# A change to a kernel

A Trainium2 kernel in raw Bass. Each change is traced through the code before it is run; then its result is given, and at the end why.

## The inputs

From the reference program:

~~~python
kernel_name = 'mk_sandwich_d1_jaxref_r4_043234'
_drawn_inputs = setup_inputs
def setup_inputs(seed: int=0):
    np.random.seed(seed)
    _w = jnp.asarray
    def _L0_attn_setup():
        import jax, jax.numpy as jnp
        import numpy as np
        D_MODEL = 256
        N_HEADS = 32
        HEAD_DIM = D_MODEL // N_HEADS
        EPS = 1e-05
        key = jax.random.key(seed)
        ks = jax.random.split(key, 6)
        B, S = (2, 512)
        scale = 1.0 / np.sqrt(D_MODEL)
        return {'x': jax.random.normal(ks[0], (B, S, D_MODEL), dtype=jnp.float32), 'Wqkv_w': jax.random.normal(ks[1], (3 * D_MODEL, D_MODEL), dtype=jnp.float32) * scale, 'Wqkv_b': jax.random.normal(ks[2], (3 * D_MODEL,), dtype=jnp.float32) * 0.01, 'gn_w': jnp.ones((D_MODEL,), dtype=jnp.float32), 'gn_b': jnp.zeros((D_MODEL,), dtype=jnp.float32), 'out_w': jax.random.normal(ks[3], (D_MODEL, D_MODEL), dtype=jnp.float32) * scale, 'out_b': jax.random.normal(ks[4], (D_MODEL,), dtype=jnp.float32) * 0.01}
    _L0_attn_in = _L0_attn_setup()
    def _L0_ffn_setup():
        import jax, jax.numpy as jnp
        import numpy as np
        TOP_K = 2
        def _ffn(x, gw, uw, dw):
            return jax.nn.silu(x @ gw.T) * (x @ uw.T) @ dw.T
        key = jax.random.key(seed)
        ks = jax.random.split(key, 8)
        w = lambda k, shape: jax.random.normal(k, shape, jnp.float32) * 0.02
        return dict(x=jax.random.normal(ks[0], (4, 512, 256), jnp.float32), gate_w=w(ks[1], (8, 256)), expert_gate=w(ks[2], (8, 704, 256)), expert_up=w(ks[3], (8, 704, 256)), expert_down=w(ks[4], (8, 256, 704)), shared_gate=w(ks[5], (704, 256)), shared_up=w(ks[6], (704, 256)), shared_down=w(ks[7], (256, 704)))
    _L0_ffn_in = _L0_ffn_setup()
    _d = {'L0_attn_x': _L0_attn_in['x'], 'L0_attn_Wqkv_w': _L0_attn_in['Wqkv_w'], 'L0_attn_Wqkv_b': _L0_attn_in['Wqkv_b'], 'L0_attn_gn_w': _L0_attn_in['gn_w'], 'L0_attn_gn_b': _L0_attn_in['gn_b'], 'L0_attn_out_w': _L0_attn_in['out_w'], 'L0_attn_out_b': _L0_attn_in['out_b'], 'L0_ffn_gate_w': _L0_ffn_in['gate_w'], 'L0_ffn_expert_gate': _L0_ffn_in['expert_gate'], 'L0_ffn_expert_up': _L0_ffn_in['expert_up'], 'L0_ffn_expert_down': _L0_ffn_in['expert_down'], 'L0_ffn_shared_gate': _L0_ffn_in['shared_gate'], 'L0_ffn_shared_up': _L0_ffn_in['shared_up'], 'L0_ffn_shared_down': _L0_ffn_in['shared_down']}
    _x0 = _d['L0_attn_x']
    _d['L0_attn_x'] = jax.random.normal(jax.random.fold_in(jax.random.key(seed), 1), (8, 512, 256), dtype=_x0.dtype)
    del _x0
    return _d
def setup_inputs(seed=0):
    import zlib
    import numpy as np
    out = dict(_drawn_inputs(seed))
    spreads = {'L0_attn_gn_w': (1.0, 0.2), 'L0_attn_gn_b': (0.0, 0.1)}
    factors = {}
    for name, (base, spread) in spreads.items():
        noise = np.random.default_rng([zlib.crc32(name.encode()), seed]).standard_normal(out[name].shape)
        drawn = base * np.exp(spread * noise) if base else spread * noise
        out[name] = jnp.asarray(drawn.astype(out[name].dtype))
    for name, factor in factors.items():
        out[name] = (out[name] * factor).astype(out[name].dtype)
    return out
~~~

## The kernel

This version passes the check below. Parts that the changes do not touch are left out, as marked.

~~~python
from contextlib import ExitStack
import concourse.bass as bass
from concourse import mybir
F32 = mybir.dt.float32
F16 = mybir.dt.float16
I32 = mybir.dt.int32
ALU = mybir.AluOpType
ACT = mybir.ActivationFunctionType
AX = mybir.AxisListType
P = 128
B, S, D = 8, 512, 256
HD = 8
TOK = B * S
NT = S // P
KD = D // P
E = 8
F = 704
FC = 6
GU = 2 * F
GJ = GU // P
TW = 256
TT = TW // P
NTILE = 2 * TOK // TW + E - 1
NCOL = NTILE * TT
NTB = TOK // P
EPS = 1e-5
X_SCALE = 2.0 ** 11
# ... lines 28 to 48 stand in the diff
def uses(b):
    first = USES_FIRST if not isinstance(b, int) or b < B - 1 else []
    second = USES_SECOND if not isinstance(b, int) or b >= 0 else []
    return sorted(first + second)
def build(nc, x_in, Wqkv, bqkv, gn_w, gn_b, Wout, bout, gate_w, eg, eu, ed, sg, su, sd, out):
    xf = x_in.rearrange("b s d -> (b s) d")
    of = out.rearrange("b s d -> (b s) d")
    with ExitStack() as ctx:
        def sb(name, cols, dt=F32, parts=P):
            return ctx.enter_context(nc.sbuf_tensor(name, [parts, cols], dt))
        def sem(name):
            return ctx.enter_context(nc.semaphore(name))
        xn2_d = nc.dram_tensor("xn2_d", (TOK, D), F32, kind="Internal").ap()
        x2_d = nc.dram_tensor("x2_d", (TOK, D), F32, kind="Internal").ap()
        acc_d = nc.dram_tensor("acc_d", (TOK + P, D), F32, kind="Internal").ap()
# ... lines 64 to 68 left out
        kv = att[:, 1024:3072].rearrange("p (t c) -> p t c", t=NT)
# ... lines 70 to 72 left out
        xhl = sb("xhl", 2 * KD * S, F16)
        xhl_v = xhl[:, :].rearrange("p (h k s) -> p h k s", h=2, k=KD)
# ... lines 75 to 82 left out
        ysb = sb("ysb", TT * D)
# ... lines 84 to 90 left out
        state = sb("state", KD * P)
        logits = sb("logits", NTB * E)
# ... lines 93 to 113 left out
        stg_gu = wgu[:, E * SLOT_GU:].bitcast(F32).rearrange("p (j d) -> p j d", j=GJ)
        stg_dn = wdn[:, E * SLOT_DN:].bitcast(F32).rearrange("p (t f) -> p t f", t=KD)
# ... lines 116 to 137 left out
        ps = [ctx.enter_context(nc.psum_tensor(f"ps{i}", [P, 512], F32)) for i in range(8)]
# ... lines 139 to 179 left out
        prep_turned = sem("prep_turned")
        prep_hi = sem("prep_hi")
        prep_lo = sem("prep_lo")
# ... lines 183 to 220 left out
        def wait(eng, s, value):
            if not (isinstance(value, int) and value <= 0):
                eng.wait_ge(s, value)
        def slot_gu(slot, h, k, j, n=1):
            return wgu[:, bass.ds(slot * SLOT_GU + ((h * KD + k) * GJ + j) * P, n * P)]
        def slot_dn(slot, c, h):
            return wdn[:, bass.ds(slot * SLOT_DN + (c * 2 + h) * D, D)]
# ... lines 228 to 231 left out
        READ = {LOGIT: (logits_made, 1, 1), STATE: (state_made, 1, 1), GMEAN: (gmean_made, 1, 1), GVAR: (gvar_made, 1, 1)}
        for k, (s1, s2) in enumerate(((xT1a_made, xT2a_made), (xT1b_made, xT2b_made))):
            READ |= {TURN1 + k: (s1, 1, 1), TURN2 + k: (s2, 1, 1), QU + k: (q_made, KD, k + 1), CTX + k: (ctx_made, KD, k + 1), OUT + k: (o_made, 2, k + 1)}
        READ |= {KV_USES[t]: (kv_made, NT, t + 1) for t in range(NT)}
        def y_bank(u, tt):
            return (y_ps, att_ps)[u][tt][:, 0:D]
        def att_bank(n):
            return att_ps[n % 2]
        def bank_ready(pe, b, n):
            here = [m for m in uses(b) if m < n and m % 2 == n % 2]
            if not here and isinstance(b, int) and b < 0:
                return
            rnd, m = (b, here[-1]) if here else (b - 1, [m for m in uses(b - 1) if m % 2 == n % 2][-1])
            s, per, count = READ[m]
            pe.wait_ge(s, (rnd + 1 if m in USES_FIRST else rnd) * per + count)
        def use_done(eng, b, n):
            before = 0 if isinstance(b, int) and b < 0 else len(USES_FIRST) + b * (len(USES_FIRST) + len(USES_SECOND))
# ... lines 249 to 258 stand in the diff
        NG = len(GROUPS)
        block = ctx.enter_context(nc.Block())
        @block.sync
        def _(sp):
            sp.dma_start(att[:, 0:1536].rearrange("p (j d) -> p j d", j=6), Wqkv.rearrange("(j p) d -> p j d", p=P)).then_inc(wqkv_staged, 16)
            sp.dma_start(att[:, 1536:2048].rearrange("p (j d) -> p j d", j=2), Wout.rearrange("(j p) d -> p j d", p=P)).then_inc(wqkv_staged, 16)
            sp.dma_start(att[0:E, 2048:2304], gate_w).then_inc(wqkv_staged, 16)
            sp.dma_start(att[0:2, 2304:2432], bqkv[0:D].rearrange("(k p) -> k p", p=P)).then_inc(wqkv_staged, 16)
            sp.dma_start(att[0:2, 2432:2560], gn_w.rearrange("(k p) -> k p", p=P)).then_inc(wqkv_staged, 16)
            sp.dma_start(att[0:2, 2560:2688], gn_b.rearrange("(k p) -> k p", p=P)).then_inc(wqkv_staged, 16)
            sp.dma_start(kvb, bqkv[D:3 * D].rearrange("(o n) -> o n", o=1).to_broadcast([P, 2 * D])).then_inc(setup_loaded, 16)
            sp.dma_start(outb, bout.rearrange("(o n) -> o n", o=1).to_broadcast([P, D])).then_inc(setup_loaded, 16)
# ... lines 271 to 280 left out
                           ed[bass.ds(e, 1)].rearrange("e d f -> (e d) f"), gu, dn)
            def load_x(b):
                sp.dma_start(xn, xf[bass.ds(b * S, S), :].rearrange("(t p) d -> p t d", p=P)).then_inc(x_loaded, 16)
            def stage_slot(s):
                sp.wait_ge(prep_turned, s * NG)
                load_expert(s - 1, stg_gu, stg_dn)
            def batch(b):
                if not isinstance(b, int) or b > 0:
# ... lines 289 to 294 stand in the diff
                    store_shared(2 * b - 2)
                sp.wait_ge(xn2_made, b + 1)
                sp.dma_start(xn2_d[bass.ds(b * S, S), :].rearrange("(t p) d -> p t d", p=P), xres).then_inc(xn2_stored, 16)
                if not isinstance(b, int) or b < B - 1:
# ... lines 299 to 305 stand in the diff
                sp.wait_ge(y_made, (t + 3) * TT)
                sp.dma_start(acc_d[bass.ds(t * TW, TW), :].rearrange("(t p) d -> p t d", p=P),
                             ysb[:, :].rearrange("p (t d) -> p t d", t=TT)).then_inc(y_stored, 16)
            sp.dma_start(acc_d[TOK:TOK + P, :], xf[0:P, :]).then_inc(setup_loaded, 16)
            sp.wait_ge(setup_turned, 8)
            load_x(0)
# ... lines 312 to 317 stand in the diff
            batch(B - 2)
            batch(B - 1)
            sp.wait_ge(x2_stored, B * 16)
            sp.wait_ge(xn2_stored, B * 16)
            sp.wait_ge(xhl_made, B * KD)
            sp.wait_ge(logits_made, B)
            sp.wait_ge(prep_lo, B * NG)
            load_expert(E - 1, last_gu, last_dn)
            for u in range(2):
# ... lines 327 to 341 left out
        def _(pool):
# ... lines 343 to 348 left out
            g.iota(iota_i, pattern=[[1, P]], base=0, channel_multiplier=0).then_inc(link_p, 1)
            pool.wait_ge(link_p, 6)
            g.affine_select(out=ident[:, :], in_=ident[:, :], compare_op=ALU.not_equal, fill=1.0, base=0,
                            pattern=[[-1, P]], channel_multiplier=1).then_inc(const_made, 1)
            g.affine_select(out=upper[:, :], in_=upper[:, :], compare_op=ALU.is_gt, fill=0.0, base=0,
                            pattern=[[1, P]], channel_multiplier=-1).then_inc(const_made, 1)
            m3 = mask[:, :].rearrange("p (h c) -> p h c", c=HD)
            g.affine_select(out=m3, in_=m3, compare_op=ALU.is_ge, fill=0.0, base=0,
                            pattern=[[-HD, P // HD], [0, HD]], channel_multiplier=1).then_inc(link_p, 1)
            pool.wait_ge(link_p, 7)
            g.affine_select(out=m3, in_=m3, compare_op=ALU.is_ge, fill=0.0, base=HD - 1,
                            pattern=[[HD, P // HD], [0, HD]], channel_multiplier=-1).then_inc(const_made, 1)
            g.tensor_copy(iota[:, :], iota_i).then_inc(const_made, 1)
            g.iota(lohi_i[:, 0:NTB], pattern=[[P, NTB]], base=0, channel_multiplier=1).then_inc(link_p, 1)
            g.iota(posi[:, 0:E], pattern=[[-1, E]], base=E, channel_multiplier=0).then_inc(link_p, 1)
# ... lines 364 to 367 left out
                pool.wait_ge(ve_made[n], b + 1)
                g.tensor_tensor(rstd[n][:, 0:cols], ve[n][:, 0:cols], mhalf[:, 0:cols], ALU.pow).then_inc(rstd_made[n], 1)
            def prep_scale(s):
                pool.wait_ge(max_made, 4 * s + 4)
                passed(pool)
                g.partition_all_reduce(mxa[:, :], mx[:, :], P, bass.bass_isa.ReduceOp.max).then_inc(maxall_made, 1)
            def batch(b):
                for step in steps(b):
# ... lines 376 to 382 stand in the diff
                        root(LNO, b, NT)
                    if step[0] == "x2":
                        root(LN2, b, NT)
            batch(-1)
            batch(0)
            with pool.Fori(1, B - 1) as b:
                batch(b)
            batch(B - 1)
            pool.wait_ge(onehot_ready, 1)
            def remainders(j, h, first):
                if not first:
# ... lines 394 to 396 left out
                if not first:
# ... lines 398 to 407 left out
            prep_scale(B)
            pool.wait_ge(idx_made, 2)
            pool.wait_ge(xn2_stored, B * 16)
            def gather_x(i, r, first):
                if not first:
# ... lines 413 to 420 left out
            def scatter(i, after=True):
# ... lines 422 to 425 left out
                for t in range(TT):
                    g.indirect_dma_start(acc_d, bass.IndirectOffsetOnAxis(ap=idxc[:, 4 + t:5 + t], axis=0), ysb[:, t * D:(t + 1) * D], None,
# ... lines 428 to 445 left out
        def _(act):
# ... lines 447 to 482 left out
            def y_out(t, u, slot, routed=None):
# ... lines 484 to 490 left out
                for tt in range(TT):
                    by = scale_of(slot, 2) if routed is None else yw[:, tt:tt + 1]
                    ins = a.activation(ysb[:, tt * D:(tt + 1) * D], y_bank(u, tt), ACT.Copy, scale=by)
                    ins.then_inc(y_made, 1)
            def ffn_step(kind, n, t0, slot):
                t, c = t0 + n // FC, n % FC
                if kind == "H":
# ... lines 498 to 502 left out
                elif kind == "D" and c == FC - 1:
                    y_out(t, 0, slot)
            def prep(s, n):
                what, k, j, w = GROUPS[n]
                act.wait_ge(prep_turned, s * NG + n + 1)
                act.wait_ge(scale_made, s + 1)
                passed(act)
                src = prep_ps[n % 2]
                if what == "gu":
                    a.activation(slot_gu(s, 0, k, j, w), src[:, 0:w * P], ACT.Copy, scale=pw[:, 4:5]).then_inc(prep_hi, 1)
                else:
                    dst = wdn[:, bass.ds(s * SLOT_DN + j * 2 * D, 4 * D)].rearrange("p (c h d) -> p c h d", c=2, h=2)[:, :, 0, :]
                    a.activation(dst, src[:, :].rearrange("p (c d) -> p c d", c=2), ACT.Copy, scale=pw[:, 5:6]).then_inc(prep_hi, 1)
            def batch(b):
                for step in steps(b):
                    kind = step[0]
                    if kind in "GDH":
                        ffn_step(kind, step[1], 2 * b - 2, 0)
                    if kind == "turn1_out":
                        use_done(act, b, TURN1)
                        a.copy(xT[:, 0, :], att_bank(TURN1)[:, :]).then_inc(xT1a_made, 1)
                    if kind == "q_out":
                        for m in range(KD):
                            use_done(act, b, QU + m)
                            a.activation(qT[:, m, :], att_bank(QU + m)[:, :], ACT.Identity, bias=colv[:, m:m + 1]).then_inc(q_made, 1)
                    if kind == "ctx_out":
                        for m in range(KD):
# ... lines 530 to 535 stand in the diff
                        for t in range(NT):
                            a.activation(orow[:, t, :], orow[:, t, :], ACT.Identity, bias=nmr[:, t:t + 1], scale=rstd[LNO][:, t:t + 1]).then_inc(o_scaled, 1)
                    if kind == "turn2_out":
                        use_done(act, b, TURN2)
                        a.copy(xT[:, 0, :], att_bank(TURN2)[:, :]).then_inc(xT2a_made, 1)
                    if kind == "xhl":
                        act.wait_ge(xT2a_made, b + 1)
                        act.wait_ge(xT2b_made, b + 1)
                        for k in range(KD):
                            if k == 0:
                                wait(act, gu_done, 2 * FC * b)
                            a.activation(xhl_v[:, 0, k, :], xT[:, k, :], ACT.Copy, scale=X_SCALE).then_inc(hi_x_made, 1)
                    if kind == "logits_out":
                        use_done(act, b, LOGIT)
                        a.copy(logits[:, bass.ds(b * NT * E, NT * E)], att_bank(LOGIT)[:, 0:NT * E]).then_inc(logits_made, 1)
            batch(-1)
            batch(0)
            with act.Fori(1, B - 1) as b:
                batch(b)
            batch(B - 1)
            for step in TAIL:
                if step[0] in "GDH":
# ... lines 558 to 563 stand in the diff
            act.wait_ge(eid_made, 1)
            def turned_x(i, r):
                act.wait_ge(xg_turned, i + 1)
                a.activation(xt16[:, r, 0], xg_ps(r), ACT.Copy, scale=X_SCALE).then_inc(xt_hi, 1)
            def routed(i, r, slot, before, turn=True):
                t = 2 * B + i
                gate_up(t, 0, slot)
                if before is not None:
                    hidden_hi(t - 1, 5)
# ... lines 573 to 616 left out
        def _(pe):
# ... lines 618 to 621 left out
            for n in range(8):
                wait(pe, setup_copied, n - 1)
                dst = att_bank(n)
                if n < 6:
                    k, j = n // 3, 2 * (n % 3)
                    for jj in range(2):
                        src = att[:, (j + jj) * D + k * P:(j + jj) * D + (k + 1) * P]
                        ins = te.transpose(dst[:, jj * P:(jj + 1) * P], src, ident[:, :])
                elif n == 6:
                    for k in range(KD):
                        for j in range(2):
                            src = att[:, 1536 + j * D + k * P:1536 + j * D + (k + 1) * P]
                            ins = te.transpose(dst[:, k * D + j * P:k * D + (j + 1) * P], src, ident[:, :])
# ... lines 635 to 669 left out
            def ffn_step(kind, n, t0, b):
                t, c = t0 + n // FC, n % FC
                if kind == "G":
                    u = n // FC
                    gate_up(t, c, 0, lambda h, k: xhl_v[:, h, k, u * TW:(u + 1) * TW], xhl_made, b * KD)
                elif kind == "D":
                    down(t, 0, c, 0)
            def prep(s, n, gu, dn):
# ... lines 678 to 684 stand in the diff
                        ins = te.transpose(dst[:, jj * P:(jj + 1) * P], gu[:, j + jj, k * P:(k + 1) * P], ident[:, :])
                else:
                    for cc in range(w):
                        for t in range(KD):
                            ins = te.transpose(dst[:, cc * D + t * P:cc * D + (t + 1) * P], dn[:, t, (j + cc) * P:(j + cc + 1) * P], ident[:, :])
                ins.then_inc(prep_turned, 1)
            def turn(b, n, rows, made, count):
                pe.wait_ge(made, count)
# ... lines 693 to 697 left out
            def batch(b):
                for step in steps(b):
                    kind = step[0]
                    if kind in "GDH":
                        ffn_step(kind, step[1], 2 * b - 2, b)
                    if kind == "turn1":
                        turn(b, TURN1, xn, xn_made, b + 2)
                    if kind == "q":
                        pe.wait_ge(xT1a_made, b + 2)
                        pe.wait_ge(xT1b_made, b + 2)
                        for m in range(KD):
                            bank_ready(pe, b, QU + m)
                            for k in range(KD):
                                ins = te.matmul(att_bank(QU + m)[:, :], wqkvT[:, k, m * P:(m + 1) * P], xT[:, k, :], start=(k == 0), stop=(k == KD - 1))
                            ins.then_inc(att_done, 1)
                    if kind == "kv":
                        t = step[1]
                        bank_ready(pe, b, KV_USES[t])
                        for k in range(KD):
                            ins = te.matmul(att_bank(KV_USES[t])[:, :], xT[:, k, t * P:(t + 1) * P], wqkvT[:, k, D:3 * D], start=(k == 0), stop=(k == KD - 1))
                        ins.then_inc(att_done, 1)
                    if kind == "state":
                        pe.wait_ge(kv_made, NT * (b + 2))
                        bank_ready(pe, b, STATE)
                        for m in range(KD):
                            for t in range(NT):
                                ins = te.matmul(att_bank(STATE)[:, m * P:(m + 1) * P], kv[:, t, m * P:(m + 1) * P],
                                                kv[:, t, D + m * P:D + (m + 1) * P], start=(t == 0), stop=(t == NT - 1))
                        ins.then_inc(att_done, 1)
                    if kind == "ctx":
                        pe.wait_ge(state_made, b + 1)
                        pe.wait_ge(q_made, KD * (b + 1))
                        for m in range(KD):
                            bank_ready(pe, b, CTX + m)
                            te.matmul(att_bank(CTX + m)[:, :], state[:, m * P:(m + 1) * P], qT[:, m, :], start=True, stop=True).then_inc(att_done, 1)
                    if kind == "group_mean":
                        pe.wait_ge(gstat_made, 2 * b + 1)
                        bank_ready(pe, b, GMEAN)
                        te.matmul(att_bank(GMEAN)[:, 0:4], mask[:, :], gst[:, 0:4], start=True, stop=True).then_inc(att_done, 1)
                    if kind == "group_var":
                        pe.wait_ge(gstat_made, 2 * b + 2)
                        bank_ready(pe, b, GVAR)
                        te.matmul(att_bank(GVAR)[:, 0:2], mask[:, :], gst[:, 8:10], start=True, stop=True).then_inc(att_done, 1)
                    if kind == "out":
                        pe.wait_ge(ctxn_made, KD * (b + 1))
                        for h in range(2):
                            bank_ready(pe, b, OUT + h)
                            for t in (2 * h, 2 * h + 1):
                                for k in range(KD):
                                    ins = te.matmul(att_bank(OUT + h)[:, (t % 2) * D:(t % 2 + 1) * D], qT[:, k, t * P:(t + 1) * P], woT[:, k, :],
# ... lines 748 to 753 stand in the diff
                    if kind == "logits":
                        pe.wait_ge(xT2a_made, b + 1)
                        pe.wait_ge(xT2b_made, b + 1)
                        bank_ready(pe, b, LOGIT)
                        for t in range(NT):
                            for k in range(KD):
                                ins = te.matmul(att_bank(LOGIT)[:, t * E:(t + 1) * E], xT[:, k, t * P:(t + 1) * P], gateT[:, k * E:(k + 1) * E],
                                                start=(k == 0), stop=(k == KD - 1))
                        ins.then_inc(att_done, 1)
            batch(-1)
            batch(0)
            with pe.Fori(1, B - 1) as b:
                batch(b)
            batch(B - 1)
            for step in TAIL:
                kind = step[0]
                if kind in "GDH":
# ... lines 771 to 776 stand in the diff
                    te.matmul(att_ps[0][:, 0:256], upper[:, :], r_m, start=True, stop=True)
                    te.matmul(att_ps[0][:, 256:512], ones[:, :], r_m, start=True, stop=True).then_inc(counted, 1)
                if kind == "route_invert":
                    pe.wait_ge(logits_made, B)
                    def invert(j, h, start, stop):
                        pe.wait_ge(onehot_made, j + 1)
                        pe.wait_ge(onehot_lo_made, j + 1)
                        for m in range(2):
                            ins = te.matmul(att_ps[1][:, 0:160], oh_lo[:, 2 * h + m, :], oh_hi[:, 2 * h + m].rearrange("p a c -> p (a c)"),
# ... lines 786 to 795 left out
            def turn_x(i, r, first):
                pe.wait_ge(xg_loaded[r], 16 * (i + 2 - r))
                if not first:
# ... lines 799 to 803 left out
            def routed(i, r, slot, before, turn=True, later=None):
# ... lines 805 to 818 left out
                down(t, r, 0, slot, 2 if isinstance(i, int) and i == 0 else 1)
                if turn:
                    turn_x(i + 1, 1 - r, isinstance(i, int) and i == 0)
# ... lines 822 to 828 left out
            pe.wait_ge(prep_lo, NSLOT * NG)
# ... lines 830 to 849 left out
        def _(dve):
            v = nc.vector
            dve.sem_inc(h_made, 2)
            dve.sem_inc(lo_made, 2)
            dve.wait_ge(setup_copied, 8)
            dve.wait_ge(setup_loaded, 48)
            dve.wait_ge(const_made, 6)
            L_FIRST, L_SECOND, L_PREP = 2, 9, 5
            links = [0]
            def linked(ins, base):
                ins.then_inc(link_v, 1)
# ... lines 861 to 867 stand in the diff
                linked(ins, base)
                passed(dve)
                for t in range(NT):
                    ins = v.bn_aggr(mv[n][:, 2 * t:2 * t + 2], st6[n][:, 6 * t:6 * t + 6])
                linked(ins, base)
                v.tensor_scalar(ve[n][:, :], mv[n].rearrange("p (t s) -> p t s", s=2)[:, :, 1], EPS, None, ALU.add).then_inc(ve_made[n], 1)
            def normalise(rows, n):
                for t in range(NT):
                    ins = v.tensor_scalar(rows[:, t, :], rows[:, t, :], mv[n][:, 2 * t:2 * t + 1], rstd[n][:, t:t + 1], ALU.subtract, ALU.mult)
# ... lines 877 to 895 left out
            def ffn_step(kind, n, t0, slot):
                if kind == "H":
# ... lines 898 to 902 left out
            def prep_max(s, n, gu, dn):
                dve.wait_ge(stage_loaded, 96 * (s + 1))
                part = gu[:, 4 * n:min(4 * n + 4, GJ), :] if n < 3 else dn
                v.tensor_reduce(mx[:, n:n + 1], part, AX.XY, ALU.max, apply_absolute_value=True).then_inc(max_made, 1)
            def prep_scale(s, base):
                dve.wait_ge(maxall_made, s + 1)
                def l2(ins):
                    linked(ins, base)
                l2(v.tensor_reduce(mxa[:, 0:1], mxa[:, 0:3], AX.X, ALU.max))
                l2(v.tensor_scalar(pw[:, 0:2], mxa[:, 0:4:3], 2.0 ** -30, None, ALU.max))
                l2(v.tensor_scalar(pw[:, 2:4].bitcast(I32), pw[:, 0:2].bitcast(I32), 0x7F800000, None, ALU.bitwise_and))
                l2(v.reciprocal(pw[:, 0:2], pw[:, 2:4]))
                v.tensor_scalar(pw[:, 4:6], pw[:, 0:2], 2.0 ** 14, None, ALU.mult)
                v.tensor_scalar(scale_of(s, 0), pw[:, 2:3], 2.0 ** -14 / X_SCALE, None, ALU.mult)
                v.tensor_scalar(scale_of(s, 1), pw[:, 0:1], 2.0 ** -17 / X_SCALE, None, ALU.mult)
                l2(v.scalar_tensor_tensor(out=pw[:, 6:7], in0=pw[:, 2:3], scalar=pw[:, 2:3], in1=pw[:, 3:4], op0=ALU.mult, op1=ALU.mult))
                v.tensor_scalar(scale_of(s, 2), pw[:, 6:7], 2.0 ** -11, None, ALU.mult).then_inc(scale_made, 1)
            def prep(s, n):
                what, k, j, w = GROUPS[n]
                dve.wait_ge(prep_hi, s * NG + n + 1)
                if what == "gu":
                    v.scalar_tensor_tensor(out=slot_gu(s, 1, k, j, w), in0=prep_ps[n % 2][:, 0:w * P], scalar=pw[:, 4:5],
                                           in1=slot_gu(s, 0, k, j, w), op0=ALU.mult, op1=ALU.subtract).then_inc(prep_lo, 1)
                else:
                    dst = wdn[:, bass.ds(s * SLOT_DN + j * 2 * D, 4 * D)].rearrange("p (c h d) -> p c h d", c=2, h=2)
                    v.scalar_tensor_tensor(out=dst[:, :, 1, :], in0=prep_ps[n % 2][:, :].rearrange("p (c d) -> p c d", c=2), scalar=pw[:, 5:6],
                                           in1=dst[:, :, 0, :], op0=ALU.mult, op1=ALU.subtract).then_inc(prep_lo, 1)
            def batch(b):
                links[0] = 0
                base = link_base(b)
                g3 = gst[:, 0:8].rearrange("p (w m s) -> p w m s", w=2, s=2)
                for step in steps(b):
                    kind = step[0]
                    if kind in "GDH":
                        ffn_step(kind, step[1], 2 * b - 2, 0)
                    if kind == "ln1_stats":
                        dve.wait_ge(x_loaded, 16 * (b + 2))
                        stats(xn, b, LN1, base)
                    if kind == "ln1_apply":
                        dve.wait_ge(rstd_made[LN1], b + 2)
                        normalise(xn, LN1).then_inc(xn_made, 1)
                    if kind == "turn1_out":
                        use_done(dve, b, TURN1 + 1)
                        v.tensor_copy(xT[:, 1, :], att_bank(TURN1 + 1)[:, :]).then_inc(xT1b_made, 1)
                    if kind == "kv_out":
                        t = step[1]
                        use_done(dve, b, KV_USES[t])
                        v.tensor_tensor(kv[:, t, :], att_bank(KV_USES[t])[:, :], kvb, ALU.add).then_inc(kv_made, 1)
                    if kind == "state_out":
                        use_done(dve, b, STATE)
                        for m in range(KD):
# ... lines 954 to 963 stand in the diff
                        for m in range(KD):
                            ins = v.bn_stats(st6[GN][:, 6 * m:6 * m + 6], qT[:, m, :])
                        linked(ins, base)
                        passed(dve)
                        for m in range(KD):
                            ins = v.bn_aggr(gst[:, 2 * m:2 * m + 2], st6[GN][:, 6 * m:6 * m + 6])
                        ins.then_inc(gstat_made, 1)
                    if kind == "group_mean":
                        use_done(dve, b, GMEAN)
                        v.tensor_scalar(gst[:, 4:8], att_bank(GMEAN)[:, 0:4], 1.0 / HD, None, ALU.mult).then_inc(gmean_made, 1)
                        dve.wait_ge(gmean_made, b + 1)
                        linked(v.tensor_tensor(gst[:, 10:12], g3[:, 0, :, 0], g3[:, 1, :, 0], ALU.subtract), base)
                        v.tensor_tensor(gst[:, 8:10], gst[:, 10:12], gst[:, 10:12], ALU.mult).then_inc(gstat_made, 1)
                    if kind == "group_var":
                        use_done(dve, b, GVAR)
                        v.scalar_tensor_tensor(out=gst[:, 12:14], in0=att_bank(GVAR)[:, 0:2], scalar=1.0 / HD, in1=g3[:, 1, :, 1],
# ... lines 980 to 982 left out
                    if kind == "ctx_norm":
                        dve.wait_ge(rstd_made[GN], b + 1)
                        linked(v.tensor_tensor(gst[:, 12:14], rstd[GN][:, 0:KD], colv[:, 2:4], ALU.mult), base)
                        linked(v.tensor_tensor(gst[:, 14:16], g3[:, 1, :, 0], gst[:, 12:14], ALU.mult), base)
                        linked(v.tensor_tensor(gst[:, 10:12], colv[:, 4:6], gst[:, 14:16], ALU.subtract), base)
                        for m in range(KD):
                            v.tensor_scalar(qT[:, m, :], qT[:, m, :], gst[:, 12 + m:13 + m], gst[:, 10 + m:11 + m], ALU.mult, ALU.add).then_inc(ctxn_made, 1)
                    if kind == "out_out":
                        for h in range(2):
                            use_done(dve, b, OUT + h)
                            for t in (2 * h, 2 * h + 1):
                                ins = v.tensor_tensor(orow[:, t, :], att_bank(OUT + h)[:, (t % 2) * D:(t % 2 + 1) * D], outb, ALU.add)
                            ins.then_inc(o_made, 1)
                    if kind == "lno_stats":
                        dve.wait_ge(o_made, 2 * (b + 1))
                        stats(orow, b, LNO, base)
                    if kind == "lno_apply":
# ... lines 1000 to 1002 left out
                    if kind == "x2":
# ... lines 1004 to 1007 left out
                        stats(xres, b, LN2, base)
                    if kind == "ln2_apply":
                        dve.wait_ge(rstd_made[LN2], b + 1)
                        dve.wait_ge(x2_stored, 16 * (b + 1))
                        normalise(xres, LN2).then_inc(xn2_made, 1)
                    if kind == "turn2_out":
                        use_done(dve, b, TURN2 + 1)
                        v.tensor_copy(xT[:, 1, :], att_bank(TURN2 + 1)[:, :]).then_inc(xT2b_made, 1)
                    if kind == "xhl":
                        dve.wait_ge(xT2b_made, b + 1)
                        for k in range(KD):
                            dve.wait_ge(hi_x_made, KD * b + k + 1)
# ... lines 1020 to 1026 stand in the diff
                batch(b)
            batch(B - 1)
            rlinks = [0]
            def rl(ins):
                ins.then_inc(rt_link, 1)
                rlinks[0] += 1
                dve.wait_ge(rt_link, rlinks[0])
            def te8(a):
                return a.rearrange("p (t e) -> p t e", e=E)
            def by_tile(a):
                return a.rearrange("p (t o) -> p t o", o=1).to_broadcast([P, NTB, E])
            rev_b = rev[:, :].rearrange("p (o e) -> p o e", o=1).to_broadcast([P, NTB, E])
            m1, m2, mr, ms = (small[:, 32 * n:32 * n + 32] for n in range(4))
            ends, tiles, tiles_i, base_, n255 = (small[:, 128 + 8 * n:136 + 8 * n] for n in range(5))
            one8 = small[:, 168:176]
            def first_of(dst, top):
                rl(v.tensor_reduce(top, te8(r_p), AX.X, ALU.max))
                rl(v.tensor_tensor(te8(r_x), te8(r_p), by_tile(top), ALU.is_equal))
                rl(v.tensor_tensor(te8(r_x), te8(r_x), rev_b, ALU.mult))
# ... lines 1046 to 1052 stand in the diff
                    ffn_step(kind, step[1], 2 * B - 2, 0)
                if kind == "prep_max":
                    prep_max(B, step[1], last_gu, last_dn)
                if kind == "prep_scale":
# ... lines 1057 to 1062 stand in the diff
                    v.tensor_tensor(te8(r_t), te8(logits[:, :]), by_tile(ms), ALU.subtract).then_inc(diff_made, 1)
                if kind == "route_top1":
                    dve.wait_ge(exp_made, 1)
                    rl(v.tensor_reduce(ms, te8(r_p), AX.X, ALU.add))
                    rl(v.reciprocal(mr, ms))
                    rl(v.tensor_tensor(te8(r_p), te8(r_p), by_tile(mr), ALU.mult))
                    first_of(r_o1, m1)
                if kind == "route_top2":
# ... lines 1071 to 1110 left out
                if kind == "route_invert":
                    def quotients(j, h, first):
                        if not first:
# ... lines 1114 to 1210 left out
def kernel(**inputs):
# ... lines 1212 to 1220 left out
    args.append(nc.dram_tensor("out_x", (B, S, D), F32, kind="ExternalOutput").ap())
# ... lines 1222 to 1224 left out
~~~

## The check

Each version is built for the chip and then run in the instruction-level simulator with its race detector on. The run must end, and the outputs must be finite and agree with the reference within bounds. A version can fail by a data race, a semaphore race, a deadlock, NaN or inf, wrong values, a read of memory that it has not written, or a refusal by the build. The simulator fills memory that was never written with NaN and refuses most reads of bytes that still belong to an earlier tile. The race detector takes semaphore waits and drains, with what follows from them, as order. Queue order serves between TensorE's matmuls and transposes, except in the row-tile case below; on another engine it does not order a compute instruction's write after an earlier compute instruction's read, whatever the distance. It also counts as data races, when nothing orders them, two engines on one PSUM bank and 32-partition quadrant, reads included; two matmuls from different row tiles of one tiling mode into one bank and quadrant; and two Pool instructions in which different Q7 cores both read or both write the same 16 partitions, the cores being counted from each operand's start partition. A wait on an engine's compute instruction covers its earlier compute instructions. Most reads of SBUF or PSUM bytes last written under another tensor's name are refused, padding included.

## Change 1, to the kernel above

~~~diff
--- before.py
+++ after.py
@@ -28,21 +28,21 @@
 SLOT_GU = 2 * KD * GU
 SLOT_DN = FC * 2 * D
 NSLOT = E + 1
-ORDER = [("ln1_stats",), ("G", 0), ("H", 0), ("ctx",), ("ctx_out",), ("G", 1), ("channel_stats",), ("H", 1), ("group_mean",), ("G", 2), ("group_var",),
-         ("D", 0), ("H", 2), ("G", 3), ("D", 1), ("ctx_norm",), ("H", 3), ("out",), ("ln1_apply",), ("out_out",), ("G", 4), ("D", 2), ("H", 4),
-         ("lno_stats",), ("turn1",), ("turn1_out",), ("G", 5), ("D", 3), ("H", 5), ("prep_max", 0), ("q",), ("lno_apply",), ("q_out",),
-         ("G", 6), ("D", 4), ("H", 6), ("x2",), ("prep_max", 1), ("kv", 0), ("kv_out", 0), ("G", 7), ("D", 5), ("H", 7), ("prep_max", 2), ("kv", 1), ("kv_out", 1),
-         ("G", 8), ("D", 6), ("H", 8), ("ln2_apply",), ("prep_max", 3), ("kv", 2), ("kv_out", 2), ("prep_scale",), ("kv", 3), ("kv_out", 3), ("turn2",),
-         ("turn2_out",), ("G", 9), ("D", 7), ("H", 9), ("prep", 0), ("logits",), ("logits_out",), ("state",), ("state_out",), ("prep", 1), ("prep", 2),
-         ("G", 10), ("D", 8), ("H", 10), ("prep", 3), ("prep", 4), ("G", 11), ("D", 9), ("H", 11), ("prep", 5), ("xhl",), ("prep", 6), ("D", 10), ("prep", 7),
-         ("D", 11), ("prep", 8)]
+ORDER = [("ln1_stats",), ("G", 0), ("H", 0), ("ctx",), ("ctx_out",), ("G", 1), ("channel_stats",), ("H", 1), ("prep_end", 4), ("G", 2),
+         ("group_mean",), ("D", 0), ("H", 2), ("group_var",), ("G", 3), ("D", 1), ("H", 3), ("prep_end", 5), ("ctx_norm",), ("G", 4), ("D", 2), ("H", 4),
+         ("ln1_apply",), ("out",), ("out_out",), ("prep_end", 6), ("G", 5), ("D", 3), ("H", 5), ("turn1",), ("turn1_out",), ("lno_stats",),
+         ("prep_end", 7), ("G", 6), ("D", 4), ("H", 6), ("q",), ("lno_apply",), ("q_out",), ("prep_end", 8), ("G", 7), ("D", 5), ("H", 7),
+         ("kv", 0), ("kv_out", 0), ("x2",), ("G", 8), ("D", 6), ("H", 8), ("kv", 1), ("kv_out", 1), ("prep_max", 0), ("kv", 2), ("kv_out", 2),
+         ("G", 9), ("D", 7), ("H", 9), ("prep_max", 1), ("ln2_apply",), ("kv", 3), ("kv_out", 3), ("prep_max", 2), ("G", 10), ("D", 8), ("H", 10),
+         ("turn2",), ("turn2_out",), ("prep_max", 3), ("state",), ("state_out",), ("prep_scale",), ("logits",), ("logits_out",),
+         ("G", 11), ("D", 9), ("H", 11), ("prep", 0), ("prep", 1), ("xhl",), ("D", 10), ("prep", 2), ("D", 11), ("prep", 3)]
 FIRST_HALF = ("ln1_stats", "ln1_apply", "turn1", "turn1_out", "q", "q_out", "kv", "kv_out", "state", "state_out")
-TAIL = [("G", 0), ("route_probs",), ("H", 0), ("G", 1), ("route_top1",), ("H", 1), ("G", 2), ("D", 0), ("H", 2), ("G", 3), ("D", 1), ("route_top2",), ("H", 3),
+TAIL = [("prep_end", 4), ("prep_end", 5), ("G", 0), ("route_probs",), ("H", 0), ("prep_end", 6), ("prep_end", 7), ("prep_end", 8), ("G", 1), ("route_top1",), ("H", 1), ("G", 2), ("D", 0), ("H", 2), ("G", 3), ("D", 1), ("route_top2",), ("H", 3),
         ("G", 4), ("D", 2), ("H", 4), ("G", 5), ("D", 3), ("route_slots",), ("H", 5), ("G", 6), ("D", 4), ("route_positions",), ("H", 6),
         ("G", 7), ("D", 5), ("route_invert",), ("H", 7), ("prep_max", 0), ("prep_max", 1), ("prep_max", 2), ("prep_max", 3), ("G", 8), ("D", 6), ("H", 8),
         ("prep_scale",), ("prep", 0), ("prep", 1), ("G", 9), ("D", 7), ("H", 9), ("prep", 2), ("prep", 3), ("G", 10), ("D", 8), ("H", 10), ("prep", 4),
         ("prep", 5), ("G", 11), ("D", 9), ("H", 11), ("prep", 6), ("prep", 7), ("prep", 8), ("D", 10), ("D", 11)]
-CTX, GMEAN, GVAR, OUT, TURN1, QU, TURN2, LOGIT, STATE = 0, 2, 3, 4, 6, 8, 14, 16, 17
+CTX, GMEAN, GVAR, OUT, TURN1, QU, TURN2, STATE, LOGIT = 0, 2, 3, 4, 6, 8, 14, 16, 17
 KV_USES = [10, 11, 12, 13]
 USES_FIRST = [TURN1, TURN1 + 1, QU, QU + 1] + KV_USES + [STATE]
 USES_SECOND = [CTX, CTX + 1, GMEAN, GVAR, OUT, OUT + 1, TURN2, TURN2 + 1, LOGIT]
@@ -249,10 +249,18 @@
             eng.wait_ge(att_done, before + uses(b).index(n) + 1)
         def steps(b):
             for step in ORDER:
-                first, shared = step[0] in FIRST_HALF, step[0] in ("G", "D", "H")
-                if isinstance(b, int) and (b < 0 and not first or b == 0 and shared or b == B - 1 and first):
+                kind = step[0]
+                prepares = kind in ("prep_max", "prep_scale", "prep")
+                if isinstance(b, int) and b < 0 and kind not in FIRST_HALF and not prepares:
+                    continue
+                if isinstance(b, int) and b <= 0 and kind in ("G", "D", "H", "prep_end"):
+                    continue
+                if isinstance(b, int) and b == B - 1 and (kind in FIRST_HALF or prepares):
                     continue
                 yield step
+            if isinstance(b, int) and b < 0:
+                for n in range(4, 9):
+                    yield "prep", n
         def xg_ps(r):
             return ps[6 + r][:, :].rearrange("p (k s) -> p k s", k=KD)
         GROUPS = [("gu", k, j, min(4, GJ - j)) for k in range(KD) for j in (0, 4, 8)] + [("dn", 0, c, 2) for c in (0, 2, 4)]
@@ -289,6 +297,8 @@
                     sp.wait_ge(xn2_stored, b * 16)
                     use_done(sp, b - 1, TURN2 + 1)
                 sp.dma_start(xres, xf[bass.ds(b * S, S), :].rearrange("(t p) d -> p t d", p=P)).then_inc(xres_loaded, 16)
+                if not isinstance(b, int) or 0 < b < B - 1:
+                    stage_slot(b + 1)
                 sp.wait_ge(x2_made, b + 1)
                 sp.dma_start(x2_d[bass.ds(b * S, S), :].rearrange("(t p) d -> p t d", p=P), xres).then_inc(x2_stored, 16)
                 if not isinstance(b, int) or b > 0:
@@ -299,7 +309,6 @@
                     if not isinstance(b, int) or b < B - 2:
                         use_done(sp, b, STATE)
                         load_x(b + 2)
-                    stage_slot(b + 1)
                 if not isinstance(b, int) or b > 0:
                     store_shared(2 * b - 1)
             def store_shared(t):
@@ -312,6 +321,7 @@
             load_stage(sg, su, sd, stg_gu, stg_dn)
             use_done(sp, -1, STATE)
             load_x(1)
+            stage_slot(1)
             batch(0)
             with sp.Fori(1, B - 2) as b:
                 batch(b)
@@ -376,7 +386,7 @@
                     if step[0] == "ln1_stats":
                         root(LN1, b + 1, NT)
                     if step[0] == "prep_scale":
-                        prep_scale(b)
+                        prep_scale(b + 1)
                     if step[0] == "ctx_norm":
                         root(GN, b, KD)
                     if step[0] == "lno_stats":
@@ -530,6 +540,8 @@
                             use_done(act, b, CTX + m)
                             a.copy(qT[:, m, :], att_bank(CTX + m)[:, :]).then_inc(ctx_made, 1)
                     if kind == "prep":
+                        prep(b + 1, step[1])
+                    if kind == "prep_end":
                         prep(b, step[1])
                     if kind == "lno_apply":
                         act.wait_ge(nmr_made, b + 1)
@@ -558,6 +570,8 @@
                     ffn_step(step[0], step[1], 2 * B - 2, 0)
                 if step[0] == "prep":
                     prep(B, step[1])
+                if step[0] == "prep_end":
+                    prep(B - 1, step[1])
                 if step[0] == "route_probs":
                     act.wait_ge(diff_made, 1)
                     a.activation(r_p, r_t, ACT.Exp).then_inc(exp_made, 1)
@@ -678,7 +692,7 @@
                 what, k, j, w = GROUPS[n]
                 if n == 0:
                     pe.wait_ge(stage_loaded, 96 * (s + 1))
-                wait(pe, prep_lo, s * NG + n - 1)
+                wait(pe, prep_lo, s * NG + max(n - 1, 0))
                 dst = prep_ps[n % 2]
                 if what == "gu":
                     for jj in range(w):
@@ -748,6 +762,8 @@
                                                     start=(k == 0), stop=(k == KD - 1))
                             ins.then_inc(att_done, 1)
                     if kind == "prep":
+                        prep(b + 1, step[1], stg_gu, stg_dn)
+                    if kind == "prep_end":
                         prep(b, step[1], stg_gu, stg_dn)
                     if kind == "turn2":
                         turn(b, TURN2, xres, xn2_made, b + 1)
@@ -771,6 +787,8 @@
                     ffn_step(kind, step[1], 2 * B - 2, B)
                 if kind == "prep":
                     prep(B, step[1], last_gu, last_dn)
+                if kind == "prep_end":
+                    prep(B - 1, step[1], stg_gu, stg_dn)
                 if kind == "route_slots":
                     pe.wait_ge(m_made, 1)
                     pe.wait_ge(xT2b_made, B)
@@ -861,7 +879,7 @@
                 links[0] += 1
                 dve.wait_ge(link_v, base + links[0])
             def link_base(b):
-                return 1 if isinstance(b, int) and b < 0 else 1 + L_FIRST + b * (L_FIRST + L_SECOND + L_PREP)
+                return 1 if isinstance(b, int) and b < 0 else 1 + L_FIRST + L_PREP + b * (L_FIRST + L_SECOND + L_PREP)
             def stats(src, b, n, base):
                 for t in range(NT):
                     ins = v.bn_stats(st6[n][:, 6 * t:6 * t + 6], src[:, t, :])
@@ -954,10 +972,12 @@
                             ins = v.tensor_tensor(state[:, m * P:(m + 1) * P], att_bank(STATE)[:, m * P:(m + 1) * P], mask[:, :], ALU.mult)
                         ins.then_inc(state_made, 1)
                     if kind == "prep_max":
-                        prep_max(b, step[1], stg_gu, stg_dn)
+                        prep_max(b + 1, step[1], stg_gu, stg_dn)
                     if kind == "prep_scale":
-                        prep_scale(b, base)
+                        prep_scale(b + 1, base)
                     if kind == "prep":
+                        prep(b + 1, step[1])
+                    if kind == "prep_end":
                         prep(b, step[1])
                     if kind == "channel_stats":
                         dve.wait_ge(ctx_made, KD * (b + 1))
@@ -1020,7 +1040,7 @@
                             v.scalar_tensor_tensor(out=xhl_v[:, 1, k, :], in0=xT[:, k, :], scalar=X_SCALE, in1=xhl_v[:, 0, k, :],
                                                    op0=ALU.mult, op1=ALU.subtract).then_inc(xhl_made, 1)
                 return links[0]
-            assert batch(-1) == L_FIRST
+            assert batch(-1) == L_FIRST + L_PREP
             n = batch(0)
             assert n == L_FIRST + L_SECOND + L_PREP, n
             with dve.Fori(1, B - 1) as b:
@@ -1046,7 +1066,7 @@
                 rl(v.tensor_reduce(mr, te8(r_x), AX.X, ALU.max))
                 rl(v.tensor_tensor(te8(dst), rev_b, by_tile(mr), ALU.is_equal))
             links[0] = 0
-            tail_base = link_base(B - 1) + L_SECOND + L_PREP
+            tail_base = link_base(B - 1) + L_SECOND
             for step in TAIL:
                 kind = step[0]
                 if kind in "GDH":
@@ -1057,6 +1077,8 @@
                     prep_scale(B, tail_base)
                 if kind == "prep":
                     prep(B, step[1])
+                if kind == "prep_end":
+                    prep(B - 1, step[1])
                 if kind == "route_probs":
                     dve.wait_ge(logits_made, B)
                     rl(v.tensor_reduce(ms, te8(logits[:, :]), AX.X, ALU.max))
~~~

### Trace

1. The diff, hunk by hunk.
 - ORDER and TAIL are rescheduled. A new kind `prep_end` 4..8 appears in both. STATE becomes use 16 (even attention bank) and LOGIT use 17 (odd).
 - `steps` gets new filters, plus `("prep", 4..8)` appended for b < 0.
 - SP moves `stage_slot(b + 1)` ahead of the x2 store, and runs `stage_slot(1)` before `batch(0)`.
 - Pool: `prep_scale(b + 1)`.
 - ACT, PE and DVE: `prep` takes slot b+1, `prep_end` takes slot b, and the tail's `prep_end` takes slot B-1.
 - PE's first-group wait becomes `s * NG + max(n - 1, 0)`.
 - DVE: `link_base`, the batch(-1) assertion and `tail_base` change. These touch prep_ps, prep_turned/hi/lo, stage_loaded, link_v, stg_gu and stg_dn.

2. Does the attention numbering still follow PE issue order? ORDER issues ctx (0,1), group_mean 2, group_var 3, out 4-5, turn1 6-7, q 8-9, kv 10-13, turn2 14-15, state 16, logits 17. That equals `sorted(first + second)`. For b=-1 the list is 6..13, 16. `use_done` adds 9 + 18b, and batch 0 starts after nine increments. The counts agree.

3. Are the two attention banks released properly after the swap?
 - STATE at b>=0 finds use 14 and waits `xT2a_made` b+1. At b=-1 it finds 12 and waits kv_made 3.
 - LOGIT finds 15 and waits xT2b_made b+1.
 - CTX at b waits for STATE of b-1: state_made b+1, which is 1 at b=0 and 8 at b=7.
 - CTX+1 at b=0 finds KV use 13 (kv_made 4), and later LOGIT of b-1 (logits_made b).
 
 Each is the latest reader of that bank.

4. xT and qT reuse. turn2_out overwrites xT after `use_done(TURN2)`, and PE issued kv 3 before that. At the next batch, ACT writes xT[:,0] after TURN1. PE's turn waited `xn_made`, which DVE signals in ln1_apply, after its xhl reads; that wait covers the earlier DVE reads. q_out waits for QU, issued after `out` read qT. These orders hold.

5. Link counts. Batch -1 has 2 for ln1 and 5 for prep_scale, so 7, and `1 + L_FIRST + L_PREP` starts batch 0. Full batches add 16. Batch 7 skips ln1 and prep_scale and keeps nine, so `tail_base = link_base(B - 1) + L_SECOND` is right.

6. Staging. Slot 0 is fully prepared in batch -1 (groups 0..3, then the appended 4..8), so `stage_slot(1)` waits prep_turned 9 with nothing from SP's batch 0 needed. SP's batch b then stages slot b+1 for b=1..6, giving slots 2..7. The restage overwrites what prep_max read. Group 8 of the old slot waits prep_lo s*9+7, which DVE signals after its prep_max, so that read is ordered.

7. Could SP's earlier stage wait hang? In batch b it needs prep_turned 9(b+1), reached at `("prep_end", 8)`. SP has already issued xres. Tile 2b-2's y_out comes after that step, and the store of tile 2b-3 ended the previous SP batch. x2 also comes later than prep_end 8. No cycle appears. The exact wait in `y_out` is left out.

8. Which prep groups does each batch run?
 - Batch -1: slot 0, groups 0..8; prep_turned 9.
 - Batch 0: `b <= 0` drops prep_end; slot 1 groups 0..3; total 13.
 - Batch 1: prep_end 4..8 of slot 1, then slot 2 groups 0..3; total 22.
 - Batch 6: slot 6 groups 4..8, slot 7 groups 0..3; total 67.
 - Batch 7: is prep_end dropped? The filter is `b == B - 1 and (kind in FIRST_HALF or prepares)`, with `prepares = kind in ("prep_max", "prep_scale", "prep")`. prep_end is in neither, and the other filter is for b <= 0. So batch 7 runs slot 7 groups 4..8 through `prep(b, step[1])`; total 72.
 
 TAIL then opens with `("prep_end", 4), ("prep_end", 5)` and later 6, 7, 8, each calling `prep(B - 1, step[1])` on ACT, PE and DVE. Groups 4..8 of slot 7 are done twice, and totals after them are 77.

9. What do the semaphores enforce on the second pass? Take group 4, bank prep_ps[0].
 - PE: `wait(pe, prep_lo, s * NG + max(n - 1, 0))` = 63+3 = 66. After batch 7 prep_lo reaches 72, so this constrains nothing about the repeat.
 - ACT: `act.wait_ge(prep_turned, s * NG + n + 1)` = 68, already met by batch 7's group 4. `scale_made` 8 is also met. ACT reads prep_ps[0] while PE may be writing its second transpose of group 4.
 - DVE: `dve.wait_ge(prep_hi, 68)` is also met, so DVE reads prep_ps[0] and slot 7's high half without waiting for the repeat's ACT write.
 
 PE's rewrite of the bank and ACT's read therefore have no order in either direction. Is there some other chain? ACT's tail begins with these two steps straight after batch 7's, and ACT's `passed(act)` body is left out, but its printed use follows a met wait rather than a new count. ACT's wait at 68 knows nothing of PE's 73rd increment. ACT and DVE also read the same bank × quadrants, and the Trainium skill's PSUM page counts any two engines there as a collision, reads included.

10. Do later groups recover? Slot 8, group 0 in the tail: ACT waits prep_turned 73, which the repeated group 4 supplies, while the real group is the 78th. The counts stay five ahead, so slot 8's handshakes are loose as well. DVE waits prep_hi 73, likewise early. High and low weight parts of expert 7 could be cut from the wrong bank contents. All totals exceed what is awaited, so no hang comes from this.

11. The max(n-1, 0) wait in ordinary batches: group 0 of slot s waits prep_lo 9s. With nine groups, group 8 and the next group 0 share bank 0, and 9s is group 8's release. Group 1 waits 9s, above the needed 9s-1. Sound there.

12. Weighing. Everything before the tail traces clean. The duplicated prep_end in batch B-1 and TAIL leaves PE writes, ACT reads and DVE reads of the prep banks unordered on every schedule. Wrong weights may follow, but the race would be met first. No count falls short, so a deadlock is unlikely. The forecast is a data race in the tail.

Verdict before the run: it fails with a data race (chance of passing: 4 in 100).

### Result

The version failed with a data race.

~~~text
PsumBankConflict: PSUM bank conflict (core 0): DVE READ(ps6) and the earlier PE WRITE(ps6) both use PSUM bank 6, partitions 0-31, and nothing orders them: the earlier instruction is PE instruction #2145 and engine DVE is only synchronized with PE instructions through #2125.
Prior Instruction I-2764 :  PE Matmult out=[dt.float32@ps6_set+384:[[512, 128], [1, 128]]] in=[dt.float32@ident_set:[[128, 128], [1, 128]], dt.float32@wgu_set+24448:[[25344, 128], [1, 128]]] start_tensor_calc=True stop_tensor_calc=True is_transpose=True tile_size=(128, 128) tile_position=(0, 0)  update:S[prep_turned]++1
Current Instruction I-6349 : DVE TensorScalarPtr wait:S[prep_hi]>=68 out=[dt.float16@wgu_set+44160:[[50688, 128], [1, 512]]] in=[dt.float32@ps6_set:[[512, 128], [1, 512]], dt.float32@pw_set+4:[[8, 128], [1, 1]], dt.float16@wgu_set+41344:[[50688, 128], [1, 512]]] op0=AluOpType.mult reverse0=False op1=AluOpType.subtract reverse1=False apply_transpose=False is_tensor_scalar_addr=False is_scalar_tensor_tensor=True is_tensor_tensor_scan=False negate_second_output=False  update:S[prep_lo]++1
~~~

## Trying a fix

Step 9 names it. The DVE wait S[prep_hi]>=68 is 7 * 9 + 4 + 1, slot 7's group 4; PE #2145 is the repeat's fourth transpose into ps6. Batch B - 1 must leave `prep_end` to TAIL, which already lists groups 4 to 8; this also cures step 10.

~~~diff
--- before.py
+++ after.py
@@ -256,5 +256,5 @@
                 if isinstance(b, int) and b <= 0 and kind in ("G", "D", "H", "prep_end"):
                     continue
-                if isinstance(b, int) and b == B - 1 and (kind in FIRST_HALF or prepares):
+                if isinstance(b, int) and b == B - 1 and (kind in FIRST_HALF or prepares or kind == "prep_end"):
                     continue
                 yield step
~~~

Batch 6 ends with prep_turned at 67, TAIL's five groups bring it to 72 and slot 8 to 81, so each wait again names its own group. SP's wait for `prep_lo` at 72 is met in TAIL before any tail store is needed, so no cycle appears. The new risk is an order that the dropped steps lent to batch 7, or a tail fault hidden so far; the printed waits of batch 7 stand without them. Chance of passing: 77 in 100.

The patched version passed the check.

The run confirms, in the simulator and not on a chip, that with `prep_end` kept out of batch `B - 1` the reported conflict is gone and no other fault shows. The patch cures the fault: groups 4 to 8 of slot 7 are prepared once. It gives up their overlap with batch 7's steps. Mending TAIL instead, by deleting its entries, was another place. That SP's load precedes the tail stores rests partly on left-out lines.

## Why change 1 failed

The deciding rule is the check's: two engines on one PSUM bank and quadrant need an order, reads included. A cumulative wait supplies that order only if its count cannot be reached before the access that must come first.

Before the change each group of a slot was prepared once, in one batch or in TAIL, so the counts of `prep_turned`, `prep_hi` and `prep_lo` each stood for one group.

A chip could be harmed too, where the accesses meet in time: by the PSUM page of the Trainium skill, overlapping accesses of two engines there raise `PSUM_COLLISION` and can return wrong data.

The trace in hindsight. The forecast of a data race was right. Steps 8 and 9 decided it: `prep_end` escapes the `B - 1` filter, and the repeated groups meet waits that old counts already satisfy. Step 7 rested on the left-out wait in `y_out`, and step 9 on the left-out body of `passed`. The pass of the patched version settles in the simulator the question of a hang in step 7. The loose slot 8 handshakes of step 10 follow from the repeat, and the patched version lacks them.

To carry over. When a pipelined schedule is split across iterations with a new step kind, count each kind's total in the prologue, first, middle and last trips and the tail. A unit of work done twice under the same counts passes its cumulative waits on old increments, and its accesses race unless something else orders them.
